# A change to a kernel

A Trainium2 kernel in raw Bass. Each change is traced through the code before it is run; then its result is given, and at the end why.

## The inputs

The reference program's inputs, by name, type and shape:

~~~text
L0_attn_x: float32 [16, 256, 128]
L0_attn_w_attn: float32 [128, 384]
L0_attn_b_attn: float32 [384]
L0_attn_w_proj: float32 [128, 128]
L0_attn_b_proj: float32 [128]
L0_ffn_router_w: float32 [128, 8]
L0_ffn_router_b: float32 [8]
L0_ffn_w1: float32 [8, 128, 1024]
L0_ffn_b1: float32 [8, 1024]
L0_ffn_w2: float32 [8, 512, 128]
L0_ffn_b2: float32 [8, 128]
L1_attn_Wq: float32 [128, 128]
L1_attn_Wk: float32 [128, 128]
L1_attn_Wv: float32 [128, 128]
L1_attn_Wo: float32 [128, 128]
L1_attn_gn_weight: float32 [128]
L1_attn_gn_bias: float32 [128]
L1_ffn_wqkv: float32 [2, 128, 1536]
L1_ffn_q_scale: float32 [2, 64]
L1_ffn_k_scale: float32 [2, 64]
L1_ffn_wo: float32 [2, 512, 128]
L1_ffn_ln_g: float32 [2, 128]
L1_ffn_ln_b: float32 [2, 128]
L1_ffn_w1: float32 [2, 128, 682]
L1_ffn_b1: float32 [2, 682]
L1_ffn_w2: float32 [2, 341, 128]
L1_ffn_b2: float32 [2, 128]
~~~

## The kernel

This version passes the check below. Parts that the changes do not touch are left out, as marked.

~~~python
import numpy as np
from contextlib import ExitStack
from dataclasses import dataclass
from typing import Callable
import concourse.bass as bass
from concourse import mybir
F32 = mybir.dt.float32
BF16 = mybir.dt.bfloat16
ACT = mybir.ActivationFunctionType
ALU = mybir.AluOpType
AX = mybir.AxisListType
P = 128
B, T = 16, 256
N = B * T
# ... lines 15 to 19 left out
LN_EXP = "natural_log_exp_and_others"
# ... lines 21 to 26 left out
def ds(start, size):
    return bass.ds(start, size)
# ... lines 29 to 35 left out
def stage_sems(nc, g, ctx, stage):
# ... lines 37 to 39 left out
    before = g.past_sems
    g.past, g.past_sems = own, sems
    def sem(name):
        sems.append(own.enter_context(nc.semaphore(f"{stage}{g.n}_{name}")))
        return sems[-1]
# ... lines 45 to 57 left out
def nothing(eng):
# ... lines 59 to 88 left out
def local_attention(nc, g, sem, room, layer, prev, load_table=True):
    U = B * CH
# ... lines 91 to 93 left out
    sq, t1, t2, tS, t3, lnn, rn, qk, v, hT = (room[x] for x in ("sq", "t1", "t2", "tS", "t3", "lnn", "rn", "qk", "v", "hT"))
    nm, ls, rl, pr, pt, oT = (room[x] for x in ("nm", "ls", "rl", "pr", "pt", "oT"))
    h_zero, h_low, h_ready, proj_ready, sq_ready = sem("h_zero"), sem("h_low"), sem("h_ready"), sem("proj_ready"), sem("sq_ready")
    shuffled, ts_ready, summed, ss_ready, ln_ready = sem("shuffled"), sem("ts_ready"), sem("summed"), sem("ss_ready"), sem("ln_ready")
# ... lines 98 to 100 left out
    mm = nc.tensor.matmul
# ... lines 102 to 228 left out
    def scalar(act):
        if load_table:
            act.preload_act_table_set(LN_EXP)
        def body(i):
            for s, b, k, j in steps(i):
                u = s - 3
                if runs(u, U):
# ... lines 236 to 238 left out
                    for h in range(2):
                        for t in range(2):
                            ins = act.activation(pr[:, (j - 3) % 2, h, t * P:(t + 1) * P], s_ps[h][:, t * P:(t + 1) * P], ACT.Exp,
                                                 bias=nm[:, (j - 3) % 2, h, t:t + 1], accum_out=ls[:, (j - 3) % 2, h, t:t + 1])
                    ins.then_inc(p_ready, 1)
                if runs(s, U):
# ... lines 245 to 247 left out
                    act.activation(sq[:, j % 2, :], qk_ps[:, :], ACT.Square).then_inc(sq_ready, 1)
                u = s - 4
                if runs(u, U):
# ... lines 251 to 253 left out
                    act.activation(pt[:, j % 2, 1, :], pt_ps[1][:, 0:T], ACT.Copy).then_inc(pt_high, 1)
                u = s - 1
                if runs(u, U):
# ... lines 257 to 262 left out
                    act.activation(v[WIN:P, c, 2, :], v_ps[WIN:P, 0:P], ACT.Copy).then_inc(v_ready, 1)
                u = s - 1
                if runs(u, U):
# ... lines 266 to 268 left out
                    act.activation(lnn[:, :], ss_ps[:, :], ACT.Ln, scale=float(2 ** 20), bias=g.tiny[:, 0:1]).then_inc(ln_ready, 1)
                    act.wait_ge(ln_ready, u + 1)
                    if at_least(u, 1):
                        act.wait_ge(qk_ready, u)
                    act.activation(rn[:, :], lnn[:, :], ACT.Exp, scale=-0.5, bias=g.tiny[:, 1:2]).then_inc(rn_ready, 1)
        rounds(act, 1, B // 2, 1, body)
    def vector(dve):
        def body(i):
            for s, b, k, j in steps(i):
                u = s - 2
                if runs(u, U):
# ... lines 280 to 283 left out
                    dve.scalar_tensor_tensor(qk[:, j % 2, :], rn[:, :], 1e12, t3[:, j % 2, :], ALU.min, ALU.mult).then_inc(qk_ready, 1)
# ... lines 285 to 296 left out
                if runs(s, U):
                    if at_least(s, 1):
                        dve.wait_ge(summed, s)
                    dve.wait_ge(sq_ready, s + 1)
# ... lines 301 to 303 left out
                if runs(u, U):
                    dve.wait_ge(s_ready, u + 1)
                    dve.tensor_reduce(nm[:, j % 2, :, :], g.bank_pair3[:, :, 0:BAND].rearrange("p h (t n) -> p h t n", t=2), AX.X, ALU.max, negate=True).then_inc(nm_ready, 1)
# ... lines 307 to 312 left out
                if j == 0 and runs(b - 2, B):
                    dve.wait_ge(wo_ready, CH * (b - 1))
                    z = tokens(g.z, b - 2)
                    dve.tensor_tensor(z, z_ps, z, ALU.add).then_inc(z_ready, 1)
        rounds(dve, 1, B // 2, 1, body)
    def there(eng, s):
        eng.wait_ge(z_ready, 2 * s + 2)
    def free(eng, bank):
        last = ((shuffled, U), (ln_ready, U), (o_ready, U), (p_ready, U), (p_ready, U), (pt_low, U), (pt_high, U), (z_ready, B))
        eng.wait_ge(*last[bank])
    return Stage(sync=nothing, tensor=tensor, scalar=scalar, vector=vector, gpsimd=gpsimd, there=there, free=free)
def pair_order(pos):
    quadrant, lane = pos // 32, pos % 32
    return 16 * quadrant + np.where(lane < 16, lane, LD // 2 + lane - 16)
def constants():
    f = {}
    eye = np.eye(P, dtype=np.float32)
    f["center"] = eye - np.float32(1 / P)
# ... lines 331 to 337 stand in the diff
    half = np.arange(0, LD, 2, dtype=np.float32)
    inv = (1.0 / np.float32(10000.0) ** (half / np.float32(LD))).astype(np.float32)
    ang = (pos[:, None] * inv[None]).astype(np.float32).astype(np.float64)
    base = ((half + 0.4 * LD) / (1.4 * LD)).astype(np.float64)
    power = (pos - T // 2) / float(WIN // 2)
    sc = base[None] ** power[:, None].astype(np.float64)
    dd = pair_order(ch % LD)
    e = dd % (LD // 2)
    sign = np.where(dd < LD // 2, -1.0, 1.0)[:, None]
    c, s, x = np.cos(ang)[:, e].T, np.sin(ang)[:, e].T * sign, sc[:, e].T
    f["l1_base"] = np.stack([np.concatenate([c * x * 8.0, c / x], 1), np.concatenate([s * x * 8.0, s / x], 1)], 1)
    d8 = ch % SD
    inv8 = (1.0 / np.float32(10000.0) ** (np.arange(0, SD, 2, dtype=np.float32) / np.float32(SD))).astype(np.float32)
    ang8 = (pos[:, None] * inv8[None]).astype(np.float32).astype(np.float64)
    c, s = np.cos(ang8)[:, d8 // 2].T, np.sin(ang8)[:, d8 // 2].T * np.where(d8 % 2 == 0, -1.0, 1.0)[:, None]
    r8 = SD ** -0.5
    f["l0_tab"] = np.stack([np.concatenate([c * r8, c], 1), np.concatenate([s * r8, s], 1)], 1)
    c, s = np.cos(ang8)[:, d8 % 4].T, np.sin(ang8)[:, d8 % 4].T * np.where(d8 < 4, -1.0, 1.0)[:, None]
    gam = 1.0 - 2.0 ** (-5.0 - (ch // SD)[:, None])
    up, down = gam ** pos[None].astype(np.float64) * r8, gam ** -pos[None].astype(np.float64)
# ... lines 358 to 371 stand in the diff
    q, n = np.arange(P)[:, None], np.arange(P)[None]
    own_first = np.where((q < WIN) & (n >= WIN), P + q - n, q - n)
    b["band_q"] = np.where((np.concatenate([q - n, own_first], 1) >= 0) & (np.concatenate([q - n, own_first], 1) <= WIN), 0, MASKED)
    f = {k: np.ascontiguousarray(v.reshape(P, -1), np.float32) for k, v in f.items()}
    b = {k: v.reshape(P, -1) for k, v in b.items()}
    return f, b
def layer_norm(nc, g, sem, room, src, dst, center, mean, shift=False, gain=None, bias=None, load=None, begin=None, prev=None, load_table=True):
    W = 2 * T
    U = N // W
    NB = 4
    LAG = 2
    sq, lnv, rstd = (room[x] for x in ("norm_sq", "norm_lnv", "norm_rstd"))
    h_zero, h_low, h_ready, c_ready, sq_ready = sem("h_zero"), sem("h_low"), sem("h_ready"), sem("c_ready"), sem("sq_ready")
    var_ready, ln_ready, r_ready, normed_ready, done = sem("var_ready"), sem("ln_ready"), sem("r_ready"), sem("normed_ready"), sem("done")
    cb, vb = g.bank[0:NB], g.bank[NB:2 * NB]
    loads, empty, arrived = begin if begin is not None else (None, None, None)
    def part(x, s):
        return x[:, s * W:(s + 1) * W]
# ... lines 390 to 410 left out
    def tensor(pe):
        for s in range(U + 1):
            if s < U:
# ... lines 414 to 422 left out
                if s >= NB:
                    pe.wait_ge(normed_ready, s - NB + 1)
                nc.tensor.matmul(cb[s % NB], center, part(dst if shift else src, s), start=True, stop=True).then_inc(c_ready, 1)
            u = s - 1
            if u >= 0:
                pe.wait_ge(sq_ready, u + 1)
                if u < NB and prev is not None:
                    prev.free(pe, NB + u)
                if u >= NB:
                    pe.wait_ge(ln_ready, u - NB + 1)
                nc.tensor.matmul(vb[u % NB], mean, sq[:, u % NB, :], start=True, stop=True).then_inc(var_ready, 1)
    def scalar(act):
        if load_table:
            act.preload_act_table_set(LN_EXP)
        for s in range(U + LAG):
            u = s - LAG
            if u >= 0:
                act.wait_ge(var_ready, u + 1)
                if u >= 2:
                    act.wait_ge(r_ready, u - 1)
                act.activation(lnv[:, u % 2, :], vb[u % NB], ACT.Ln, bias=g.tiny[:, 2:3]).then_inc(ln_ready, 1)
            if s < U:
                act.wait_ge(c_ready, s + 1)
                if s >= NB:
                    act.wait_ge(var_ready, s - NB + 1)
                act.activation(sq[:, s % NB, :], cb[s % NB], ACT.Square).then_inc(sq_ready, 1)
            if u >= 0:
                act.wait_ge(ln_ready, u + 1)
                if u >= NB:
                    act.wait_ge(normed_ready, u - NB + 1)
                act.activation(rstd[:, u % NB, :], lnv[:, u % 2, :], ACT.Exp, scale=-0.5).then_inc(r_ready, 1)
    def vector(dve):
        for u in range(U):
            dve.wait_ge(r_ready, u + 1)
            dve.tensor_tensor(part(dst, u), cb[u % NB], rstd[:, u % NB, :], ALU.mult).then_inc(normed_ready, 1)
            if gain is not None:
                dve.wait_ge(normed_ready, u + 1)
# ... lines 460 to 468 left out
def norm_room(ctx, nc, g):
    W = 2 * T
    shapes = dict(norm_sq=[P, 4, W], norm_lnv=[P, 2, W], norm_rstd=[P, 4, W])
    return {k: ctx.enter_context(nc.sbuf_tensor(f"{k}{g.n}", v, F32)) for k, v in shapes.items()}
def norm_alone(nc, g, src, dst, center, mean, gain=None, bias=None, begin=None, at_end=nothing):
    with ExitStack() as ctx:
        g.n += 1
        sem, past_sems = stage_sems(nc, g, ctx, "ln")
        norm = layer_norm(nc, g, sem, norm_room(ctx, nc, g), src, dst, center, mean, gain=gain, bias=bias, begin=begin)
        in_one_block(nc, past_sems, [norm])
def gated_ffn(nc, g, sem, room, layer, last, prev):
    W = 2 * T
    U = N // W
# ... lines 482 to 487 left out
    def part(x, s):
        return x[:, ds(s * W, W)] if not isinstance(s, int) else x[:, s * W:(s + 1) * W]
# ... lines 490 to 545 left out
        if bank in down_bank:
# ... lines 547 to 550 left out
def attended_layers(nc, g, late):
    W = 2 * T
    with ExitStack() as ctx:
        g.n += 1
        sem, past_sems = stage_sems(nc, g, ctx, "l1")
        def of(name):
            return lambda x: sem(f"{name}_{x}")
        def sb(name, shape):
            return ctx.enter_context(nc.sbuf_tensor(f"l1{g.n}_{name}", shape, F32))
# ... lines 560 to 562 left out
        room = {k: sb(k, v) for k, v in shapes.items()}
        at = 0
# ... lines 565 to 574 left out
def project_residual(nc, g, w, bias):
    W = 2 * T
    U = N // W
    with ExitStack() as ctx:
        g.n += 1
        sem, past_sems = stage_sems(nc, g, ctx, "pj")
        out_ready, x_ready = sem("out_ready"), sem("x_ready")
        block = ctx.enter_context(nc.Block())
        def part(x, s):
            return x[:, ds(s * W, W)] if not isinstance(s, int) else x[:, s * W:(s + 1) * W]
# ... lines 585 to 609 left out
TRI = 384
def small_head_softmax(nc, g, w, tab, bias):
    U = B * EACH
# ... lines 613 to 617 left out
    with ExitStack() as ctx:
        g.n += 1
        def sb(name, shape, dt=F32):
            return ctx.enter_context(nc.sbuf_tensor(f"ss{g.n}_{name}", shape, dt))
        sem, past_sems = stage_sems(nc, g, ctx, "ss")
        hT = sb("hT", [P, T])
        xb = sb("xb", [P, 2 * T])
        turn = sb("turn", [P, 2 * T])
# ... lines 626 to 633 left out
        t1, t2 = (g.z[:, 8 * TRI + n * 2 * T:8 * TRI + (n + 1) * 2 * T] for n in range(2))
# ... lines 635 to 639 left out
        mm = nc.tensor.matmul
# ... lines 641 to 646 left out
        def place(k, e, lag):
            n = (EACH * k + e - lag) % (2 * EACH)
            return n // EACH, n % EACH
# ... lines 650 to 721 left out
        def _(pool):
# ... lines 723 to 727 left out
            def total(b, k):
# ... lines 729 to 753 left out
        def _(act):
# ... lines 755 to 773 left out
            def body(i):
                for s, b, k, e in steps(i):
                    u = s - 1
                    if runs(u, U):
# ... lines 778 to 781 left out
                        for t, (c0, c1) in enumerate(((0, P), (P, TRI))):
                            for h in range(2):
                                ins = act.activation(pr[:, ee % SLOTS, h, c0:c1], s_ps[ee % 2][h][:, c0:c1], ACT.Exp,
                                                     bias=nm[:, ee % 2, t, h:h + 1], accum_out=ls[:, ee % 2, t, h:h + 1])
# ... lines 786 to 860 left out
def retention(nc, g, w, tab):
# ... lines 862 to 866 left out
    with ExitStack() as ctx:
        g.n += 1
        def sb(name, shape, dt=F32):
            return ctx.enter_context(nc.sbuf_tensor(f"re{g.n}_{name}", shape, dt))
        sem, past_sems = stage_sems(nc, g, ctx, "re")
        hT = sb("hT", [P, T])
        turn = sb("turn", [P, 2 * T])
# ... lines 874 to 880 left out
        t1 = sb("t1", [P, 2 * T])
# ... lines 882 to 887 left out
        mm = nc.tensor.matmul
# ... lines 889 to 963 left out
        def _(pool):
            def carry(b):
                if at_least(b, 1):
                    pool.wait_ge(vp_ready, b)
                pool.tensor_copy(hT[:, :], tokens(g.hn, b)).then_inc(h_ready, 1)
                pool.wait_ge(h_ready, b + 1)
            def rotate(b, k):
                pool.wait_ge(turned, b + 1)
                pool.tensor_tensor(t2[:, :], turn[:, :], tab[:, 1, :], ALU.mult).then_inc(t2_ready, 1)
# ... lines 973 to 975 left out
                pool.tensor_tensor(qk[:, k, :], t1[:, :], t2[:, :], ALU.add).then_inc(qk_ready, 1)
# ... lines 977 to 989 left out
        def _(act):
            def values(b, k):
# ... lines 992 to 998 left out
                act.activation(vn[:, :], v_ps[:, 0:P], ACT.Copy).then_inc(v_ready, 1)
            def keys(b, k, jj):
# ... lines 1001 to 1003 left out
                act.activation(kz[:, k, jj, :], qk[:, k, T:2 * T], ACT.Copy, scale=g.own8[:, jj:jj + 1]).then_inc(kz_ready, 1)
            def keys_by_token(b):
# ... lines 1006 to 1008 left out
                act.activation(kt[:, :], kt_ps, ACT.Copy).then_inc(kt_ready, 1)
            def body(i):
                for s, b, k, r in steps(i):
                    if r == 0:
                        if runs(b, B):
                            keys_by_token(b)
                        if runs(b - 1, B):
                            act.wait_ge(ol_ready, b)
                            act.activation(tokens(g.hn, b - 1), ol[1 - k][:, 0:T], ACT.Copy).then_inc(out_ready, 1)
# ... lines 1018 to 1028 left out
        def _(dve):
            def rotate(b):
# ... lines 1031 to 1034 left out
                dve.stream_shuffle(turn[:, :], head_ps, [lane ^ 4 for lane in range(32)]).then_inc(turned, 1)
            def state(b, k):
# ... lines 1037 to 1039 left out
                dve.scalar_tensor_tensor(st[:, k, :], st_ps, float(SD), g.head_mean, ALU.mult, ALU.mult).then_inc(st_ready, 1)
            def body(i):
                for s, b, k, r in steps(i):
                    if runs(b, B):
# ... lines 1044 to 1046 left out
                        for jl in range(2):
                            dve.tensor_tensor(pr[:, r, jl, :, :], g.bank_quad3[:, :, jl * T:(jl + 1) * T], g.tri_01.unsqueeze(1).to_broadcast([P, 4, T]), ALU.mult).then_inc(p_ready, 1)
                    if r == 0 and runs(b, B):
                        state(b, k)
                    if r == 1 and runs(b + 2, B):
                        rotate(b + 2)
            rotate(0)
            rotate(1)
# ... lines 1055 to 1149 stand in the diff
            link(dve.tensor_copy(ends[0][:, :], full[:, :]))
            e, k = 0, 1
            while k < EX:
                dve.tensor_copy(ends[1 - e][:, 0:k], ends[e][:, 0:k])
# ... lines 1154 to 1180 stand in the diff
    UP, DOWN = 2 * FH + 2 * WC, FH + P
    DEEP = 4
    with ExitStack() as ctx:
        g.n += 1
        def sb(name, shape, dt=F32):
            return ctx.enter_context(nc.sbuf_tensor(f"ex{g.n}_{name}", shape, dt))
        sem, past_sems = stage_sems(nc, g, ctx, "ex")
        xb = sb("xb", [P, DEEP, P + 1])
        ids = sb("ids", [P, BLOCKS], mybir.dt.uint32)
# ... lines 1190 to 1193 left out
        xb_ready = [sem(f"xb_ready{k}") for k in range(DEEP)]
# ... lines 1195 to 1197 left out
        xT_ps, xT_ready, up_staged, down_staged, g_ready, a_ready, sg_ready, y_ready, down_ready, out_ready, id_ready = (sem(x) for x in names)
        block = ctx.enter_context(nc.Block())
# ... lines 1200 to 1202 left out
        def scattered(u):
            k = u % DEEP
            return stored[k], 16 * (in_turn[k] * (turn - 1) + u // DEEP + 1)
        def expert_of(eng, u):
            return eng.value_load(g.block_expert[0:1, u:u + 1], min_val=0, max_val=EX - 1)
        @block.sync
        def _(sp):
            for s in range(BLOCKS):
# ... lines 1211 to 1217 stand in the diff
        def _(pool):
            for s in range(BLOCKS + 4):
                if s < BLOCKS:
                    e = expert_of(pool, s)
                    if s >= 2:
                        pool.wait_ge(y_ready, s - 1)
                    pool.tensor_copy(w_up[s % 2], g.l0_w1[:, ds(e * UP, UP)]).then_inc(up_staged, 1)
                    pool.wait_ge(up_staged, s + 1)
                u = s - 4
                if u >= 0:
                    pool.wait_ge(id_ready, u + 1)
                    pool.wait_ge(out_ready, u + 1)
                    pool.indirect_dma_start(out=g.token_y, out_offset=bass.IndirectOffsetOnAxis(ap=ids[:, u:u + 1], axis=0),
                                            in_=out[:, u % DEEP, :], in_offset=None).then_inc(stored[u % DEEP], 16)
# ... lines 1232 to 1234 left out
        def _(pe):
            mm = nc.tensor.matmul
# ... lines 1237 to 1241 left out
            for s in range(BLOCKS + 2):
                if s < BLOCKS:
                    pe.wait_ge(xb_ready[s % DEEP], 16 * (s // DEEP + 1))
                    if s >= 1:
                        pe.wait_ge(xT_ready, s)
                    nc.tensor.transpose(g.bank[0][:, 0:P], xb[:, s % DEEP, 0:P], g.ident32).then_inc(xT_ps, 1)
# ... lines 1248 to 1267 left out
        def _(act):
            for s in range(BLOCKS + 1):
                if s < BLOCKS:
# ... lines 1271 to 1273 left out
                    act.activation(xT[:, s % 2, :], g.bank[0][:, 0:P], ACT.Copy).then_inc(xT_ready, 1)
                u, m = s - 1, (s - 1) % 2
                if u >= 0:
# ... lines 1277 to 1279 left out
                    for c in range(WC):
                        at = 2 * FH + WC + c
# ... lines 1282 to 1284 left out
        def _(dve):
            for s in range(BLOCKS + 3):
                u, m = s - 3, (s - 3) % 2
                if u >= 0:
                    dve.wait_ge(down_ready, u + 1)
                    if u >= DEEP:
                        dve.wait_ge(*scattered(u - DEEP))
                    dve.tensor_tensor(out[:, u % DEEP, :], down_ps[m][:, 0:P], w_down[m][:, FH:DOWN], ALU.add).then_inc(out_ready, 1)
                u, m = s - 1, (s - 1) % 2
                if 0 <= u < BLOCKS:
# ... lines 1295 to 1297 left out
                    dve.tensor_copy(w_down[m], g.l0_w2[:, ds(e * DOWN, DOWN)]).then_inc(down_staged, 1)
# ... lines 1299 to 1304 left out
                if s < BLOCKS:
                    dve.wait_ge(xb_ready[s % DEEP], 16 * (s // DEEP + 1))
                    dve.tensor_copy(ids[:, s:s + 1], xb[:, s % DEEP, P:P + 1].bitcast(mybir.dt.uint32)).then_inc(id_ready, 1)
def collect(nc, g, turn):
    with ExitStack() as ctx:
        g.n += 1
        yt = g.z[:, :].rearrange("p (t c) -> p t c", t=TILES)
        sem, past_sems = stage_sems(nc, g, ctx, "co")
        turned, x_ready = sem("turned"), sem("x_ready")
# ... lines 1314 to 1321 left out
        def _(pe):
            for q in range(TILES // 4):
                pe.wait_ge(g.fetched[q], 16 * turn)
# ... lines 1325 to 1330 left out
        def _(dve):
            for q in range(TILES // 4):
                dve.wait_ge(turned, q + 1)
                x = g.x[:, q * 4 * P:(q + 1) * 4 * P]
                dve.scalar_tensor_tensor(x, g.bank[q % 2], 0.5, x, ALU.mult, ALU.add).then_inc(x_ready, 1)
EARLY = ("l0_w1", "l0_w2")
LATE = ("l1_w", "l1_wo", "l1_w1", "l1_w2")
WEIGHTS = dict(router_w=EX, router_b=EX, l0_w1=EX * (2 * FH + 2 * FH // P), l0_w2=EX * (FH + P),
               l0_w=3 * P, l0_qkv_b=3, l0_wp=P, l0_bp=1, r1_w=3 * P, r1_wo=P, r1_gain=1, r1_bias=1,
               l1_w=2 * 3 * CH * P, l1_wo=2 * CH * P, l1_s=2 * 4, l1_gain=2, l1_bias=2, l1_w1=2 * 2 * HID, l1_b1=2 * 6, l1_w2=2 * 3 * P, l1_b2=2)
def split_columns(t, sizes):
    out, at = {}, 0
    for name, n in sizes.items():
        out[name] = t[:, at:at + n]
        at += n
# ... lines 1346 to 1352 stand in the diff
    f, b = ({k: v.shape[1] for k, v in c.items()} for c in (f, b))
    with ExitStack() as ctx:
        def sb(name, shape, dt=F32):
            return ctx.enter_context(nc.sbuf_tensor(name, shape, dt))
        cf, cb, wt = sb("cf", [P, sum(f.values())]), sb("cb", [P, sum(b.values())], BF16), sb("wt", [P, sum(sizes(COMMON).values())])
        n_early, n_late = (sum(sizes(x).values()) for x in (EARLY, LATE))
        big = sb("big", [P, max(n_early, n_late)])
        c32, c16 = split_columns(cf, f), split_columns(cb, b)
        w = {**split_columns(wt, sizes(COMMON)), **split_columns(big, sizes(EARLY)), **split_columns(big, sizes(LATE))}
        g = Shared()
        g.center = c32["center"]
        g.mean = c32["mean"]
        g.head64 = c32["head64"]
        g.ones = c32["ones"]
        g.tiny = c32["tiny"]
        g.l1_base = c32["l1_base"]
        g.l0_tab = c32["l0_tab"]
# ... lines 1370 to 1376 stand in the diff
        g.own8 = c32["own8"]
        g.row_of = c32["row_of"]
        g.spare = c32["spare"]
        g.block_of = c32["block_of"]
        g.ident = c16["ident"]
        g.tri_q = c16["tri_q"]
        g.band_q = c16["band_q"]
        g.router_w = w["router_w"]
        g.router_b = w["router_b"]
# ... lines 1386 to 1402 left out
        g.l1_w2 = w["l1_w2"]
        g.l1_b2 = w["l1_b2"]
        psum = ctx.enter_context(nc.psum_tensor("psum", [P, 8, 512], F32))
        g.bank = [psum[:, k, :] for k in range(8)]
        g.bank_pair2, g.bank_pair3, g.bank_pair4 = (psum[:, k:k + 2, :] for k in range(2, 5))
# ... lines 1408 to 1413 stand in the diff
        g.l1_wqkv = [g.l1_w[:, l * 3 * CH * P:(l + 1) * 3 * CH * P].rearrange("p (n c k) -> p n c k", n=3, c=CH) for l in range(2)]
        g.l1_wo = [g.l1_wo[:, l * CH * P:(l + 1) * CH * P].rearrange("p (c k) -> p c k", c=CH) for l in range(2)]
        g.l1_tab = [tabs[:, l].rearrange("p a q n -> p a (q n)") for l in range(2)]
        g.l1_w1 = [g.l1_w1[:, l * 2 * HID:(l + 1) * 2 * HID] for l in range(2)]
# ... lines 1418 to 1432 stand in the diff
                sp.dma_start(g.x[:, q * N // 4:(q + 1) * N // 4], x_in[:, q * N // 4:(q + 1) * N // 4]).then_inc(x_there[q], 16)
# ... lines 1434 to 1454 stand in the diff
            if s % 2 == 0:
                pe.wait_ge(x_there[s // 2], 16)
        def scaled_tabs(dve):
            for l in range(2):
                for a in range(2):
                    for q in range(2):
                        n = l * 4 + a * 2 + q
                        ins = dve.tensor_scalar(tabs[:, l, a, q, :], base[:, a, q * T:(q + 1) * T], g.l1_s[:, n:n + 1], None, ALU.mult)
            ins.then_inc(g.tabled, 1)
        g.scaled_tabs = scaled_tabs
        g.sent = ctx.enter_context(nc.semaphore("sent"))
        g.scattered = [ctx.enter_context(nc.semaphore(f"scattered{k}")) for k in range(4)]
        g.fetched = [ctx.enter_context(nc.semaphore(f"fetched{q}")) for q in range(TILES // 4)]
# ... lines 1468 to 1477 stand in the diff
            norm_alone(nc, g, g.x, g.hn, g.center, g.mean)
            small_head_softmax(nc, g, g.l0_w.rearrange("p (n c) -> p n c", n=3), l0_tab, g.l0_qkv_b)
            project_residual(nc, g, g.l0_wp, g.l0_bp)
        def l1_ffn():
            late = (big[:, 0:n_late], late_in, g.late_loaded) if not g.late_there else None
            g.late_there = True
            attended_layers(nc, g, late)
        def l1_attn():
            norm_alone(nc, g, g.x, g.hn, g.center, g.mean)
            retention(nc, g, g.r1_w.rearrange("p (n c) -> p n c", n=3), r1_tab)
            norm_alone(nc, g, g.hn, g.hn, g.head_center, g.head_mean, gain=g.r1_gain, bias=g.r1_bias)
# ... lines 1489 to 1493 left out
        stored = ctx.enter_context(nc.semaphore("out_stored"))
# ... lines 1495 to 1501 left out
def lay_out(x):
# ... lines 1503 to 1511 left out
    ch = np.arange(P)
# ... lines 1513 to 1531 left out
        wl.append(np.stack([m.reshape(P, CH, P) for m in (q[:, turned], k[:, turned], v)], 1).reshape(P, -1))
        for order in (own, other):
# ... lines 1534 to 1563 left out
~~~

## The check

Each version is built for the chip and then run in the instruction-level simulator with its race detector on. The run must end, and the outputs must be finite and agree with the reference within bounds. A version can fail by a data race, a semaphore race, a deadlock, NaN or inf, wrong values, a read of memory that it has not written, or a refusal by the build. The simulator fills memory that was never written with NaN and refuses most reads of bytes that still belong to an earlier tile.

## Change 1, to the kernel above

~~~diff
--- before.py
+++ after.py
@@ -331,7 +331,6 @@
     f["mean"] = np.full((P, P), 1 / P, np.float32)
     ch = np.arange(P)
     f["tiny"] = np.tile(np.array([1e-18, 10 * np.log(2.0), EPS, 0], np.float32), (P, 1))
-    f["spare"] = N + np.arange(P)[:, None] * BLOCKS + np.arange(BLOCKS)[None]
     f["head64"] = (ch[:, None] // LD == ch[None] // LD).astype(np.float32)
     f["ones"] = np.ones((P, P), np.float32)
     pos = np.arange(T, dtype=np.float32)
@@ -358,14 +357,17 @@
     f["r1_tab"] = np.stack([np.concatenate([c * up, c * down], 1), np.concatenate([s * up, s * down], 1)], 1)
     f["head_center"] = eye - (ch[:, None] // SD == ch[None] // SD) / SD
     f["head_mean"] = (ch[:, None] // SD == ch[None] // SD) / SD
-    f["before"] = (ch[:, None] < ch[None]).astype(np.float32)
     b = {}
+    b["before"] = (ch[:, None] < ch[None]).astype(np.float32)
+    b["ones16"] = np.ones((P, P), np.float32)
     b["ident"] = eye
     f["ident32"] = eye
     seen = np.triu(np.ones((P, P)))
     f["tri_01"] = np.concatenate([seen, seen], 1)
     f["own8"] = (ch[:, None] % 32 // SD == np.arange(4)[None]).astype(np.float32)
     b["tri_q"] = (1 - seen.T) * MASKED
+    f["spare"] = N + np.arange(2 * EX - 1)[None] * P + np.arange(P)[:, None]
+    f["region"] = np.tile(np.arange(EX) * (REGION // P), (P, 1))
     f["row_of"] = np.arange(P)[:, None] * TILES + np.arange(TILES)[None]
     f["down8"] = np.tile(8.0 - np.arange(8), (P, 1))
     f["block_of"] = np.tile(np.arange(BLOCKS), (P, 1))
@@ -1055,95 +1057,191 @@
             rounds(dve, 1, B // 2 - 1, 2, body)
 EX, FH = 8, 512
 TILES = N // P
+REGION = N + P
 BLOCKS = TILES + EX - 1
-def route(nc, g, turn):
+def norm_and_route(nc, g, turn, begin=None):
+    W = 2 * T
+    U = N // W
+    PER = W // P
+    NB = 3
+    GROUPS = ((0, 1), (1, 2), (2, 4), (4, 6), (6, 8))
+    ends_with = {u1 - 1: n for n, (u0, u1) in enumerate(GROUPS)}
+    MOST = PER * max(u1 - u0 for u0, u1 in GROUPS)
+    I32 = mybir.dt.int32
+    loads, spare_rows, arrived, rest_there = begin if begin is not None else (None, None, None, nothing)
     with ExitStack() as ctx:
         g.n += 1
         def sb(name, shape, dt=F32):
             return ctx.enter_context(nc.sbuf_tensor(f"ro{g.n}_{name}", shape, dt))
         sem, past_sems = stage_sems(nc, g, ctx, "ro")
-        I32 = mybir.dt.int32
-        logit = sb("logit", [P, TILES, EX])
-        score = sb("score", [P, TILES, EX])
-        onehot = sb("onehot", [P, TILES, EX])
-        run = [sb(f"run{k}", [P, TILES, EX]) for k in range(2)]
-        top = sb("top", [P, TILES])
-        top2 = sb("top2", [P, TILES])
-        full = sb("full", [P, EX])
-        full_i = sb("full_i", [P, EX], I32)
+        room = norm_room(ctx, nc, g)
+        sq, lnv, rstd = (room[x] for x in ("norm_sq", "norm_lnv", "norm_rstd"))
+        logit, score = sb("logit", [P, MOST, EX]), sb("score", [P, MOST, EX])
+        top, top2 = sb("top", [P, MOST]), sb("top2", [P, MOST])
+        onehot = sb("onehot", [P, TILES, EX], BF16)
+        count = sb("count", [P, MOST, EX])
+        taken = sb("taken", [P, len(GROUPS) + 1, EX])
+        added = sb("added", [P, EX])
+        total = sb("total", [P, MOST, EX])
+        pos = sb("pos", [P, MOST])
+        full, full_i = sb("full", [P, EX]), sb("full_i", [P, EX], I32)
         ends = [sb(f"ends{k}", [P, EX]) for k in range(2)]
-        first = sb("first", [P, EX])
-        total = sb("total", [P, TILES, EX])
-        pos = sb("pos", [P, TILES])
-        owner = sb("owner", [P, BLOCKS, EX])
-        owned = sb("owned", [P, BLOCKS])
+        owner, owned, row = sb("owner", [P, BLOCKS, EX]), sb("owned", [P, BLOCKS]), sb("row", [P, BLOCKS])
+        stop = sb("stop", [P, EX], I32)
         xt = sb("xt", [P, TILES, P + 1])
-        logits_ready, onehot_ready, counts_ready, xt_ps, xt_ready, place_ready, step = (sem(x) for x in (
-            "logits_ready", "onehot_ready", "counts_ready", "xt_ps", "xt_ready", "place_ready", "step"))
-        id_ready = sem("id_ready")
+        names = ("c_ready", "sq_ready", "var_ready", "ln_ready", "r_ready", "normed_ready", "xt_ps", "xt_ready", "logits_ready", "logged",
+                 "onehot_ready", "taken_ready", "rank_ready", "rank_read", "place_ready", "stop_ps", "stop_ready", "id_ready", "step")
+        (c_ready, sq_ready, var_ready, ln_ready, r_ready, normed_ready, xt_ps, xt_ready, logits_ready, logged,
+         onehot_ready, taken_ready, rank_ready, rank_read, place_ready, stop_ps, stop_ready, id_ready, step) = (sem(x) for x in names)
         block = ctx.enter_context(nc.Block())
-        lg_ps = g.bank[0][:, 0:TILES * EX].rearrange("p (t e) -> p t e", e=EX)
-        pre_ps = g.bank[1][:, 0:TILES * EX].rearrange("p (t e) -> p t e", e=EX)
-        cnt_ps = g.bank[2][:, 0:TILES * EX].rearrange("p (t e) -> p t e", e=EX)
+        cb, vb = g.bank[0:NB], g.bank[NB:NB + 2]
+        lg_ps, rank_ps = (g.bank[k][:, 0:MOST * EX].rearrange("p (t e) -> p t e", e=EX) for k in (5, 6))
+        xt_bank = g.bank[7]
+        def part(x, s):
+            return x[:, s * W:(s + 1) * W]
         @block.sync
         def _(sp):
+            if begin is not None:
+                loads(sp)
             set_back(sp, past_sems)
+            sp.wait_ge(stop_ready, 1)
+            for e in range(EX):
+                at = sp.value_load(stop[0:1, e:e + 1], min_val=0, max_val=EX * REGION)
+                sp.dma_start(g.sorted_x[ds(at, P), :], g.spare_rows[:, e, :]).then_inc(g.spared, 16)
+            sp.wait_ge(g.spared, 16 * (EX * turn + 1))
             if turn == 1:
                 sp.wait_ge(g.early_there, 16)
                 sp.wait_ge(g.tabled, 1)
         @block.tensor
         def _(pe):
-            for t in range(TILES):
-                ins = nc.tensor.matmul(lg_ps[:, t, :], g.hn[:, t * P:(t + 1) * P], g.router_w, start=(t == 0), stop=(t == TILES - 1), skip_group_check=True)
-            ins.then_inc(logits_ready, 1)
-            def turn_tokens(q):
-                if q >= 4:
-                    pe.wait_ge(xt_ready, q - 3)
-                for k in range(4):
-                    t = 4 * q + k
-                    ins = nc.tensor.transpose(g.bank[3 + q % 4][:, k * P:(k + 1) * P], g.hn[:, t * P:(t + 1) * P], g.ident32)
-                ins.then_inc(xt_ps, 1)
-            for q in range(4):
-                turn_tokens(q)
-            pe.wait_ge(onehot_ready, 1)
-            nc.tensor.matmul(g.bank[1][:, 0:TILES * EX], g.before, onehot[:, :, :].rearrange("p t e -> p (t e)"), start=True, stop=True)
-            nc.tensor.matmul(g.bank[2][:, 0:TILES * EX], g.ones, onehot[:, :, :].rearrange("p t e -> p (t e)"), start=True, stop=True).then_inc(counts_ready, 1)
-            for q in range(4, TILES // 4):
-                turn_tokens(q)
+            mm = nc.tensor.matmul
+            for s in range(U + 5):
+                if s < U:
+                    if begin is not None:
+                        arrived(pe, s)
+                    if s >= NB:
+                        pe.wait_ge(normed_ready, s - NB + 1)
+                    mm(cb[s % NB], g.center, part(g.x, s), start=True, stop=True).then_inc(c_ready, 1)
+                u = s - 1
+                if 0 <= u < U:
+                    pe.wait_ge(sq_ready, u + 1)
+                    if u >= 2:
+                        pe.wait_ge(ln_ready, u - 1)
+                    mm(vb[u % 2], g.mean, sq[:, u % 4, :], start=True, stop=True).then_inc(var_ready, 1)
+                n = ends_with.get(s - 4)
+                if n is not None:
+                    t0, t1 = (PER * u for u in GROUPS[n])
+                    k = t1 - t0
+                    pe.wait_ge(onehot_ready, n + 1)
+                    if n >= 1:
+                        pe.wait_ge(taken_ready, n)
+                        pe.wait_ge(rank_read, n)
+                    mm(rank_ps[:, 0:k, :], g.ones, taken[:, n, :].unsqueeze(1).to_broadcast([P, k, EX]), start=True, stop=False, skip_group_check=True)
+                    mm(rank_ps[:, 0:k, :], g.before, onehot[:, t0:t1, :], start=False, stop=False, skip_group_check=True)
+                    for d in range(1, k):
+                        ins = mm(rank_ps[:, d:k, :], g.ones16, onehot[:, t0:t1 - d, :], start=False, stop=(d == k - 1), skip_group_check=True)
+                    ins.then_inc(rank_ready, 1)
+                u = s - 3
+                if 0 <= u < U:
+                    if u == 0:
+                        rest_there(pe)
+                    pe.wait_ge(normed_ready, u + 1)
+                    if u >= 1:
+                        pe.wait_ge(xt_ready, u)
+                    for k in range(PER):
+                        t = PER * u + k
+                        ins = nc.tensor.transpose(xt_bank[:, k * P:(k + 1) * P], g.hn[:, t * P:(t + 1) * P], g.ident32)
+                    ins.then_inc(xt_ps, 1)
+                    n = [m for m, (u0, u1) in enumerate(GROUPS) if u0 <= u < u1][0]
+                    if n >= 1 and u == GROUPS[n][0]:
+                        pe.wait_ge(logged, n)
+                    for k in range(PER):
+                        t = PER * u + k
+                        at = t - PER * GROUPS[n][0]
+                        ins = mm(lg_ps[:, at, :], g.hn[:, t * P:(t + 1) * P], g.router_w, start=True, stop=True, skip_group_check=True)
+                    ins.then_inc(logits_ready, 1)
+            pe.wait_ge(taken_ready, len(GROUPS))
+            pe.wait_ge(rank_read, len(GROUPS))
+            mm(rank_ps[:, 0, :], g.ones, taken[:, len(GROUPS), :], start=True, stop=True, skip_group_check=True).then_inc(stop_ps, 1)
         @block.scalar
         def _(act):
-            for q in range(TILES // 4):
-                act.wait_ge(xt_ps, q + 1)
-                act.activation(xt[:, 4 * q:4 * q + 4, 0:P], g.bank[3 + q % 4].rearrange("p (t c) -> p t c", t=4), ACT.Copy).then_inc(xt_ready, 1)
+            act.preload_act_table_set(LN_EXP)
+            for s in range(U + 4):
+                u = s - 4
+                if u >= 0:
+                    act.wait_ge(xt_ps, u + 1)
+                    act.activation(xt[:, PER * u:PER * (u + 1), 0:P], xt_bank.rearrange("p (t c) -> p t c", t=PER), ACT.Copy).then_inc(xt_ready, 1)
+                u = s - 2
+                if 0 <= u < U:
+                    act.wait_ge(var_ready, u + 1)
+                    if u >= 2:
+                        act.wait_ge(r_ready, u - 1)
+                    act.activation(lnv[:, u % 2, :], vb[u % 2], ACT.Ln, bias=g.tiny[:, 2:3]).then_inc(ln_ready, 1)
+                if s < U:
+                    act.wait_ge(c_ready, s + 1)
+                    if s >= 4:
+                        act.wait_ge(var_ready, s - 3)
+                    act.activation(sq[:, s % 4, :], cb[s % NB], ACT.Square).then_inc(sq_ready, 1)
+                if 0 <= u < U:
+                    act.wait_ge(ln_ready, u + 1)
+                    if u >= 4:
+                        act.wait_ge(normed_ready, u - 3)
+                    act.activation(rstd[:, u % 4, :], lnv[:, u % 2, :], ACT.Exp, scale=-0.5).then_inc(r_ready, 1)
         @block.vector
         def _(dve):
-            count = [0]
+            links = [0]
             def link(ins):
-                count[0] += 1
+                links[0] += 1
                 ins.then_inc(step, 1)
-                dve.wait_ge(step, count[0])
-            each = lambda x, n=TILES: x.unsqueeze(1).to_broadcast([P, n, EX])
-            one = lambda x, n=TILES: x.unsqueeze(2).to_broadcast([P, n, EX])
-            dve.tensor_copy(xt[:, :, P].bitcast(mybir.dt.uint32), g.row_of).then_inc(id_ready, 1)
-            if turn == 1:
-                g.scaled_tabs(dve)
-            dve.wait_ge(logits_ready, 1)
-            link(dve.tensor_tensor(logit[:, :, :], lg_ps, each(g.router_b), ALU.add))
-            link(dve.reduce_max(top[:, :], logit[:, :, :], AX.X))
-            link(dve.tensor_tensor(score[:, :, :], logit[:, :, :], one(top[:, :]), ALU.is_equal))
-            link(dve.tensor_tensor(score[:, :, :], score[:, :, :], each(g.down8), ALU.mult))
-            link(dve.reduce_max(top2[:, :], score[:, :, :], AX.X))
-            dve.tensor_tensor(onehot[:, :, :], score[:, :, :], one(top2[:, :]), ALU.is_equal).then_inc(onehot_ready, 1)
-            dve.wait_ge(counts_ready, 1)
-            link(dve.tensor_copy(run[0][:, :, :], cnt_ps))
-            cur = 0
-            k = 1
-            while k < TILES:
-                dve.tensor_copy(run[1 - cur][:, 0:k, :], run[cur][:, 0:k, :])
-                link(dve.tensor_tensor(run[1 - cur][:, k:, :], run[cur][:, k:, :], run[cur][:, 0:TILES - k, :], ALU.add))
-                cur, k = 1 - cur, 2 * k
-            inc = run[cur]
-            link(dve.tensor_scalar(full[:, :], inc[:, TILES - 1, :], float(P - 1), None, ALU.add))
+                dve.wait_ge(step, links[0])
+            def choose(n):
+                u0, u1 = GROUPS[n]
+                t0, t1 = PER * u0, PER * u1
+                k = t1 - t0
+                each = lambda x: x.unsqueeze(1).to_broadcast([P, k, EX])
+                one = lambda x: x.unsqueeze(2).to_broadcast([P, k, EX])
+                lg, sc = logit[:, 0:k, :], score[:, 0:k, :]
+                dve.wait_ge(logits_ready, u1)
+                dve.tensor_tensor(lg, lg_ps[:, 0:k, :], each(g.router_b), ALU.add).then_inc(logged, 1)
+                dve.wait_ge(logged, n + 1)
+                link(dve.reduce_max(top[:, 0:k], lg, AX.X))
+                link(dve.tensor_tensor(sc, lg, one(top[:, 0:k]), ALU.is_equal))
+                link(dve.tensor_tensor(sc, sc, each(g.down8), ALU.mult))
+                link(dve.reduce_max(top2[:, 0:k], sc, AX.X))
+                dve.tensor_tensor(onehot[:, t0:t1, :], sc, one(top2[:, 0:k]), ALU.is_equal).then_inc(onehot_ready, 1)
+                link(dve.tensor_tensor(count[:, 0:k, :], sc, one(top2[:, 0:k]), ALU.is_equal))
+                link(dve.reduce_sum(added[:, :], count[:, 0:k, :].rearrange("p t e -> p e t"), AX.X))
+                dve.tensor_tensor(taken[:, n + 1, :], taken[:, n, :], added[:, :], ALU.add).then_inc(taken_ready, 1)
+                dve.wait_ge(taken_ready, n + 1)
+            def place(n):
+                t0, t1 = (PER * u for u in GROUPS[n])
+                k = t1 - t0
+                dve.wait_ge(rank_ready, n + 1)
+                dve.wait_ge(onehot_ready, n + 1)
+                dve.tensor_tensor(total[:, 0:k, :], rank_ps[:, 0:k, :], onehot[:, t0:t1, :], ALU.mult).then_inc(rank_read, 1)
+                dve.wait_ge(rank_read, n + 1)
+                link(dve.reduce_sum(pos[:, 0:k], total[:, 0:k, :], AX.X))
+                dve.tensor_copy(g.place[:, t0:t1], pos[:, 0:k]).then_inc(place_ready, 1)
+                dve.wait_ge(place_ready, n + 1)
+            for s in range(U + 5):
+                u = s - 2
+                if 0 <= u < U:
+                    dve.wait_ge(r_ready, u + 1)
+                    dve.tensor_tensor(part(g.hn, u), cb[u % NB], rstd[:, u % 4, :], ALU.mult).then_inc(normed_ready, 1)
+                if s == 2:
+                    rest_there(dve)
+                    dve.tensor_copy(xt[:, :, P].bitcast(mybir.dt.uint32), g.row_of).then_inc(id_ready, 1)
+                    link(dve.tensor_copy(taken[:, 0, :], g.region))
+                if ends_with.get(s - 4) is not None:
+                    place(ends_with[s - 4])
+                if ends_with.get(s - 3) is not None:
+                    choose(ends_with[s - 3])
+            each = lambda x: x.unsqueeze(1).to_broadcast([P, BLOCKS, EX])
+            one = lambda x: x.unsqueeze(2).to_broadcast([P, BLOCKS, EX])
+            dve.wait_ge(stop_ps, 1)
+            dve.tensor_copy(stop[:, :], rank_ps[:, 0, :]).then_inc(stop_ready, 1)
+            link(dve.scalar_tensor_tensor(full[:, :], g.region, -float(P), rank_ps[:, 0, :], ALU.mult, ALU.add))
+            link(dve.tensor_scalar(full[:, :], full[:, :], float(P - 1), None, ALU.add))
             link(dve.tensor_copy(full_i[:, :], full[:, :]))
             link(dve.tensor_scalar(full_i[:, :], full_i[:, :], 7, None, ALU.arith_shift_right))
             link(dve.tensor_copy(full[:, :], full_i[:, :]))
@@ -1154,27 +1252,29 @@
                 link(dve.tensor_tensor(ends[1 - e][:, k:], ends[e][:, k:], ends[e][:, 0:EX - k], ALU.add))
                 e, k = 1 - e, 2 * k
             end = ends[e]
-            link(dve.tensor_tensor(first[:, :], end[:, :], full[:, :], ALU.subtract))
-            link(dve.tensor_scalar(first[:, :], first[:, :], float(P), None, ALU.mult))
-            link(dve.tensor_tensor(total[:, :, :], pre_ps, inc[:, :, :], ALU.add))
-            link(dve.tensor_tensor(total[:, :, :], total[:, :, :], each(first[:, :]), ALU.add))
-            link(dve.tensor_tensor(total[:, :, :], total[:, :, :], cnt_ps, ALU.subtract))
-            link(dve.tensor_tensor(total[:, :, :], total[:, :, :], onehot[:, :, :], ALU.mult))
-            link(dve.reduce_sum(pos[:, :], total[:, :, :], AX.X))
-            dve.tensor_copy(g.place[:, :], pos[:, :])
-            link(dve.tensor_tensor(owner[:, :, :], one(g.block_of, BLOCKS), each(end[:, :], BLOCKS), ALU.is_ge))
+            link(dve.tensor_tensor(owner[:, :, :], one(g.block_of), each(end[:, :]), ALU.is_ge))
             link(dve.reduce_sum(owned[:, :], owner[:, :, :], AX.X))
             link(dve.tensor_scalar(owned[:, :], owned[:, :], float(EX - 1), None, ALU.min))
-            dve.tensor_copy(g.block_expert[:, :], owned[:, :]).then_inc(place_ready, 1)
+            dve.tensor_copy(g.block_expert[:, :], owned[:, :])
+            link(dve.tensor_scalar(full[:, :], full[:, :], -1.0, float(REGION // P), ALU.mult, ALU.add))
+            link(dve.tensor_tensor(owner[:, :, :], owner[:, :, :], each(full[:, :]), ALU.mult))
+            link(dve.reduce_sum(row[:, :], owner[:, :, :], AX.X))
+            link(dve.tensor_tensor(row[:, :], row[:, :], g.block_of, ALU.add))
+            link(dve.tensor_scalar(row[:, :], row[:, :], float(P), None, ALU.mult))
+            link(dve.tensor_copy(g.block_row[:, :], row[:, :]))
+            if turn == 1:
+                g.scaled_tabs(dve)
         @block.gpsimd
         def _(pool):
-            pool.wait_ge(place_ready, 1)
+            if begin is not None:
+                spare_rows(pool)
             pool.wait_ge(id_ready, 1)
-            pool.wait_ge(g.cleared, 64)
-            for t in range(TILES):
-                pool.wait_ge(xt_ready, t // 4 + 1)
-                pool.indirect_dma_start(out=g.sorted_x, out_offset=bass.IndirectOffsetOnAxis(ap=g.place[:, t:t + 1], axis=0),
-                                        in_=xt[:, t, :], in_offset=None).then_inc(g.sent, 16)
+            for n, (u0, u1) in enumerate(GROUPS):
+                pool.wait_ge(place_ready, n + 1)
+                for t in range(PER * u0, PER * u1):
+                    pool.wait_ge(xt_ready, t // PER + 1)
+                    pool.indirect_dma_start(out=g.sorted_x, out_offset=bass.IndirectOffsetOnAxis(ap=g.place[:, t:t + 1], axis=0),
+                                            in_=xt[:, t, :], in_offset=None).then_inc(g.sent, 16)
             pool.wait_ge(g.sent, 16 * TILES * turn)
 def experts(nc, g, turn):
     WC = FH // P
@@ -1211,7 +1311,8 @@
                 if s >= DEEP:
                     sp.wait_ge(xT_ps, s - DEEP + 1)
                     sp.wait_ge(id_ready, s - DEEP + 1)
-                sp.dma_start(xb[:, s % DEEP, :], g.sorted_x[s * P:(s + 1) * P, :]).then_inc(xb_ready[s % DEEP], 16)
+                at = sp.value_load(g.block_row[0:1, s:s + 1], min_val=0, max_val=EX * REGION + (EX - 2) * P)
+                sp.dma_start(xb[:, s % DEEP, :], g.sorted_x[ds(at, P), :]).then_inc(xb_ready[s % DEEP], 16)
                 if s == DEEP - 1:
                     set_back(sp, past_sems)
         @block.gpsimd
@@ -1346,7 +1447,7 @@
     return out
 def sizes(names):
     return {k: WEIGHTS[k] for k in names}
-FIRST = ("center", "mean", "tiny", "spare")
+FIRST = ("center", "mean", "tiny")
 COMMON = tuple(k for k in WEIGHTS if k not in EARLY + LATE)
 def program(nc, x_in, common_in, early_in, late_in, const_in, const16_in, x_out, phases=None):
     f, b = constants()
@@ -1370,7 +1471,8 @@
         g.r1_tab = c32["r1_tab"]
         g.head_center = c32["head_center"]
         g.head_mean = c32["head_mean"]
-        g.before = c32["before"]
+        g.before, g.ones16 = c16["before"], c16["ones16"]
+        g.region = c32["region"]
         g.ident32 = c32["ident32"]
         g.tri_01 = c32["tri_01"]
         g.down8 = c32["down8"]
@@ -1408,6 +1510,7 @@
         g.bank_quad3 = psum[:, 3:7, :]
         g.x, g.z, g.hn = sb("x", [P, N]), sb("z", [P, N]), sb("hn", [P, N])
         g.place, g.block_expert = sb("place", [P, TILES], mybir.dt.uint32), sb("block_expert", [P, BLOCKS], mybir.dt.int32)
+        g.block_row, g.spare_rows = sb("block_row", [P, BLOCKS], mybir.dt.int32), sb("spare_rows", [P, 2 * EX - 1, P + 1])
         tabs = sb("tabs", [P, 2, 2, 2, 2 * T // 2])
         l0_tab, r1_tab, base = (x.rearrange("p (a n) -> p a n", a=2) for x in (g.l0_tab, g.r1_tab, g.l1_base))
         g.big_rest = big[:, n_late:]
@@ -1418,15 +1521,13 @@
         g.l1_b1 = [g.l1_b1[:, l * 6:(l + 1) * 6] for l in range(2)]
         g.l1_w2 = [g.l1_w2[:, l * 3 * P:(l + 1) * 3 * P].rearrange("p (c k) -> p c k", c=3) for l in range(2)]
         g.l1_b2 = [g.l1_b2[:, l:l + 1] for l in range(2)]
-        g.sorted = [nc.dram_tensor(f"sorted{k}", (BLOCKS * P, P + 1), F32, kind="Internal").ap() for k in range(2)]
-        g.token_y = nc.dram_tensor("token_y", (N + BLOCKS * P, P), F32, kind="Internal").ap()
-        g.cleared = ctx.enter_context(nc.semaphore("cleared"))
-        FULL = N // (P + 1) * (P + 1)
+        g.sorted_x = nc.dram_tensor("sorted_x", (EX * REGION + (EX - 1) * P, P + 1), F32, kind="Internal").ap()
+        g.token_y = nc.dram_tensor("token_y", (N + (2 * EX - 1) * P, P), F32, kind="Internal").ap()
+        g.spared = ctx.enter_context(nc.semaphore("spared"))
         HEAD = sum(f[k] for k in FIRST)
         head_there, loaded, zeroed, named = (ctx.enter_context(nc.semaphore(x)) for x in ("head_there", "loaded", "zeroed", "named"))
         x_there = [ctx.enter_context(nc.semaphore(f"x_there{q}")) for q in range(4)]
         g.early_there, g.tabled = (ctx.enter_context(nc.semaphore(x)) for x in ("early_there", "tabled"))
-        rest = sb("rest", [P, BLOCKS * (P + 1) - FULL])
         def first_loads(sp):
             sp.dma_start(cf[:, 0:HEAD], const_in[:, 0:HEAD]).then_inc(head_there, 16)
             for q in range(4):
@@ -1434,21 +1535,17 @@
             sp.dma_start(wt[:, :], common_in).then_inc(loaded, 16)
             sp.dma_start(cf[:, HEAD:], const_in[:, HEAD:]).then_inc(loaded, 16)
             sp.dma_start(cb[:, :], const16_in).then_inc(loaded, 16)
+            sp.dma_start(big[:, 0:n_early], early_in).then_inc(g.early_there, 16)
             sp.wait_ge(named, 1)
-            for x in g.sorted:
-                flat = x.rearrange("(p n) c -> p (n c)", p=P)
-                sp.dma_start(flat[:, 0:FULL], g.z[:, 0:FULL]).then_inc(g.cleared, 16)
-                sp.dma_start(flat[:, FULL:], rest[:, :]).then_inc(g.cleared, 16)
-            sp.dma_start(big[:, 0:n_early], early_in).then_inc(g.early_there, 16)
-            sp.wait_ge(loaded, 48)
-        def empty_rows(pool):
-            pool.memset(g.z[:, 0:FULL], 0.0)
-            pool.memset(rest[:, :], 0.0).then_inc(zeroed, 1)
+            sp.dma_start(g.sorted_x[EX * REGION:, :].rearrange("(k p) c -> p k c", p=P), g.spare_rows[:, EX:, :]).then_inc(g.spared, 16)
+        def spare_rows(pool):
+            pool.memset(g.spare_rows[:, :, :], 0.0).then_inc(zeroed, 1)
             pool.wait_ge(zeroed, 1)
-            pool.wait_ge(head_there, 16)
-            column = lambda x: x.rearrange("p (r c) -> p r c", c=P + 1)[:, :, P].bitcast(mybir.dt.uint32)
-            pool.tensor_copy(column(g.z[:, 0:FULL]), g.spare[:, 0:FULL // (P + 1)])
-            pool.tensor_copy(column(rest[:, :]), g.spare[:, FULL // (P + 1):]).then_inc(named, 1)
+            pool.wait_ge(loaded, 48)
+            pool.tensor_copy(g.spare_rows[:, :, P].bitcast(mybir.dt.uint32), g.spare).then_inc(named, 1)
+            pool.wait_ge(named, 1)
+        def rest_there(eng):
+            eng.wait_ge(loaded, 48)
         def arrived(pe, s):
             if s == 0:
                 pe.wait_ge(head_there, 16)
@@ -1468,10 +1565,8 @@
         g.moe_turns = 0
         g.late_there, g.late_loaded = False, ctx.enter_context(nc.semaphore("late_loaded"))
         def moe():
-            g.sorted_x = g.sorted[g.moe_turns]
             g.moe_turns += 1
-            norm_alone(nc, g, g.x, g.hn, g.center, g.mean, begin=(first_loads, empty_rows, arrived) if g.moe_turns == 1 else None)
-            route(nc, g, g.moe_turns)
+            norm_and_route(nc, g, g.moe_turns, begin=(first_loads, spare_rows, arrived, rest_there) if g.moe_turns == 1 else None)
             experts(nc, g, g.moe_turns)
             collect(nc, g, g.moe_turns)
         def l0_attn():
~~~

### Trace

**Step 1, the hunks in order.**
- Constants: `spare` becomes [P, 15]; `region` [P, 8] is new; `before` moves to bf16; `ones16` is new.
- `norm_and_route` replaces a norm stage plus `route`. Banks: `cb` 0-2, `vb` 3-4, `lg_ps` 5, `rank_ps` 6, `xt_bank` 7. It has nineteen stage semaphores and two tables, `stop` and `row`.
- `experts`: blocks are loaded from `g.block_row` instead of `s * P`.
- `FIRST` loses `spare`; `g.block_row`, `g.spare_rows`, one `sorted_x` and a smaller `token_y` appear; `rest` and `cleared` go.
- First loads: `early_in` moves earlier, the tail of `sorted_x` is written on `g.spared`, and `sp.wait_ge(loaded, 48)` leaves.
- `moe` calls the merged stage.

**Step 2, constants and head load.** Is the first load still a prefix? The dictionary begins `center`, `mean`, `tiny`, and `HEAD` sums exactly those. `g.ones16`, `g.before` and `g.region` are all bound from tables whose columns come from the same dictionaries. REGION = 4224, so `region` holds 33e on every partition. Summed by `g.ones` over 128 partitions it gives 4224e, an exact fp32 integer.

**Step 3, the removed wait on `loaded`.** Who now covers `cf[:, HEAD:]`, `wt` and `cb`? PE calls `rest_there(pe)` at u = 0 (s = 3), before the first use of `ident32` and `router_w`. The rank matmuls come later, at s = 4. DVE calls it at s = 2, before `g.row_of`, `g.region`, `router_b` and `down8`. Pool waits `loaded` 48 before `g.spare`. ACT reads only `g.tiny`, in the head, and its Ln follows PE's wait on `head_there` through `c_ready` and `var_ready`. Each reader has a line of its own.

**Step 4, norm pipeline and its banks.** U = 8, PER = 4. At s = 3 PE rewrites `cb[0]` after `normed_ready` 1. That multiply waited on `r_ready`, which follows Square on the same bank, so neither ACT nor DVE is still in it. `vb[u % 2]` at u = 2 waits `ln_ready` 1. `sq[s % 4]` at s = 4 waits `var_ready` 1; `rstd` at u = 4 waits `normed_ready` 1; `lnv` at u = 2 waits `r_ready` 1. Bank 7 is rewritten after `xt_ready` u. The last trips, s = 7 and u = 7, follow the same indices.

**Step 5, can the engines lock?** PE trip s needs normed of tile s-3, done in DVE trip s-1. Before that, DVE trip s-2 holds `place` for end s-6 and `choose` for end s-5. Their rank matmuls and logits are issued in PE trip s-2, which is already past. ACT trip s-1 needs c of s-1 and the transpose of s-5, both earlier in PE order. At the tight point s = 4: rank 0 needs `onehot_ready` 1 from DVE trip 3, whose logits came in PE trip 3. Logits of u = 1 need `logged` 1, also from DVE trip 3. Then DVE trip 4 runs place 0 and choose 1. PE trip 5 needs `onehot_ready` 2, `taken_ready` 1 and `rank_read` 1, all from that trip. The last group ends at u = 7: its rank is at s = 11 and its place at s = 11, inside U + 5 = 13. No cycle.

**Step 6, rank arithmetic and PSUM bits.** The group opens with `start=True` over all `0:k` tiles. `before` adds strictly earlier partitions, and trip d adds tiles t0..t1-d into d..k. So tile j receives j-1, ..., 0, each once. Only the opening matmul clears bank 6, and its columns cover every later one, so the accumulation is sound as the Trainium skill's PSUM page describes. The logits in bank 5 all start and never accumulate, and a clear leaves data alone, by that same page. bf16 holds 0 and 1 exactly, and both operands of each bf16 matmul are bf16.

**Step 7, DVE chains.** The `onehot` write does not stop DVE, but `place(n)` waits `onehot_ready` n+1 before reading it and runs before `choose(n+1)` overwrites `sc`. `taken[:, 0]` is linked before PE can see `onehot_ready` 1; later slots have `taken_ready`. `total`, `pos`, `added` and `count` are linked or waited on before reuse. Each instruction has at most one PSUM input, for example `rank_ps` with `onehot`, or `rank_ps` with `g.region`.

**Step 8, block rows.** `full` = -128·33e + stop = the count of expert e, then ceil by shift. `row` = 128·(s + Σ over finished experts of (33 - blocks)), which is 4224e + 128·(s - first). Past the last block all eight owners count: 128·(264 + s - total). The total is at least 32 and s at most 38, so the largest offset is 8·4224 + 6·128. Together with 128 rows, that ends exactly at the tensor's 8·4224 + 7·128. The `max_val` agrees.

**Step 9, unwritten rows of `sorted_x`.** A last partial block reads at most 127 rows after its stop; `sp.dma_start(g.sorted_x[ds(at, P), :], g.spare_rows[:, e, :])` writes 128 there. Region 7 with 4096 tokens ends at 4224, inside. Tail blocks were filled in turn 1. Spare ids run from N to N + 15·128 - 1, inside `token_y`, and no two blocks share a row.

**Step 10, is the spare write ordered with the scatters?** Nothing on Pool waits `g.spared`, so the spare DMAs and the tail DMA can fly beside the scatters. The rows decide: scatters reach 4224e..stop-1, spares stop..stop+127, tail from 8·4224. They are disjoint by the values. Only a detector charging an indirect write with the whole tensor would object, and how it counts that is not printed.

**Step 11, `g.spared`.** Turn 1: 16 + 8·16 = 144 = 16·(8+1). Turn 2 adds 128, giving 272 = 16·17. Only full totals are awaited, so shared counting on one semaphore is harmless. `named` rises once, after the memset and the ids, and both Pool and SP wait on it. Turn 2 reuses `sorted_x`, but turn 1's reads were consumed through `xb_ready`.

**Step 12, space.** Global growth is 7740 + 156 - 4128 - 576 + 512 = 3704 bytes per partition. The merged stage now holds `norm_room` (20480) with `xt` (16512), while several route tables shrink to eight tiles. Late shapes of other stages are left out, so no total can be formed.

**Step 13, weighing.** No fault was met on the printed lines. The riskiest new access is the spare DMA beside the scatters, closed by value through `stop` and the REGION margin of P rows; an unseen space total is the lesser doubt. The forecast is a pass.

Verdict before the run: it passes the check (chance of passing: 81 in 100).

### Result

The version passed the check. It also gave the right result on a Trainium2 chip.

## Why change 1 passed

A near version failed with a data race:

~~~text
RaceCondition: Single-core race (core 0)
WRITE(token_y) without proper synchronization with prior op WRITE(token_y) that updates scattered0 to 160, but this WRITE only waited on scattered0 >= 144. Both are SDMA packets (numbered per (queue, engine) ring, over the whole run, in the order their producers registered them): prior is packet #68 on SWDGE queue 0 (qPoolDynamic) engine 0; current is packet #69 on SWDGE queue 0 (qPoolDynamic) engine 0: same ring (engine 0), but no packet from #68 up to (not including) #69 carries DMB or WB, and a bit on the later packet itself orders nothing before it. Remedy: DMB or WB on the earlier packet  [cut]
[cut]
~~~

From that version to this one:

~~~diff
--- before.py
+++ after.py
@@ -367,5 +367,5 @@
     f["own8"] = (ch[:, None] % 32 // SD == np.arange(4)[None]).astype(np.float32)
     b["tri_q"] = (1 - seen.T) * MASKED
-    f["spare"] = N + np.arange(EX + 1)[None] * P + np.arange(P)[:, None]
+    f["spare"] = N + np.arange(2 * EX - 1)[None] * P + np.arange(P)[:, None]
     f["region"] = np.tile(np.arange(EX) * (REGION // P), (P, 1))
     f["row_of"] = np.arange(P)[:, None] * TILES + np.arange(TILES)[None]
@@ -1261,5 +1261,5 @@
             link(dve.reduce_sum(row[:, :], owner[:, :, :], AX.X))
             link(dve.tensor_tensor(row[:, :], row[:, :], g.block_of, ALU.add))
-            link(dve.tensor_scalar(row[:, :], row[:, :], float(EX * REGION // P), float(P), ALU.min, ALU.mult))
+            link(dve.tensor_scalar(row[:, :], row[:, :], float(P), None, ALU.mult))
             link(dve.tensor_copy(g.block_row[:, :], row[:, :]))
             if turn == 1:
@@ -1312,5 +1312,5 @@
                     sp.wait_ge(xT_ps, s - DEEP + 1)
                     sp.wait_ge(id_ready, s - DEEP + 1)
-                at = sp.value_load(g.block_row[0:1, s:s + 1], min_val=0, max_val=EX * REGION)
+                at = sp.value_load(g.block_row[0:1, s:s + 1], min_val=0, max_val=EX * REGION + (EX - 2) * P)
                 sp.dma_start(xb[:, s % DEEP, :], g.sorted_x[ds(at, P), :]).then_inc(xb_ready[s % DEEP], 16)
                 if s == DEEP - 1:
@@ -1511,5 +1511,5 @@
         g.x, g.z, g.hn = sb("x", [P, N]), sb("z", [P, N]), sb("hn", [P, N])
         g.place, g.block_expert = sb("place", [P, TILES], mybir.dt.uint32), sb("block_expert", [P, BLOCKS], mybir.dt.int32)
-        g.block_row, g.spare_rows = sb("block_row", [P, BLOCKS], mybir.dt.int32), sb("spare_rows", [P, EX + 1, P + 1])
+        g.block_row, g.spare_rows = sb("block_row", [P, BLOCKS], mybir.dt.int32), sb("spare_rows", [P, 2 * EX - 1, P + 1])
         tabs = sb("tabs", [P, 2, 2, 2, 2 * T // 2])
         l0_tab, r1_tab, base = (x.rearrange("p (a n) -> p a n", a=2) for x in (g.l0_tab, g.r1_tab, g.l1_base))
@@ -1522,6 +1522,6 @@
         g.l1_w2 = [g.l1_w2[:, l * 3 * P:(l + 1) * 3 * P].rearrange("p (c k) -> p c k", c=3) for l in range(2)]
         g.l1_b2 = [g.l1_b2[:, l:l + 1] for l in range(2)]
-        g.sorted_x = nc.dram_tensor("sorted_x", (EX * REGION + P, P + 1), F32, kind="Internal").ap()
-        g.token_y = nc.dram_tensor("token_y", (N + (EX + 1) * P, P), F32, kind="Internal").ap()
+        g.sorted_x = nc.dram_tensor("sorted_x", (EX * REGION + (EX - 1) * P, P + 1), F32, kind="Internal").ap()
+        g.token_y = nc.dram_tensor("token_y", (N + (2 * EX - 1) * P, P), F32, kind="Internal").ap()
         g.spared = ctx.enter_context(nc.semaphore("spared"))
         HEAD = sum(f[k] for k in FIRST)
@@ -1538,5 +1538,5 @@
             sp.dma_start(big[:, 0:n_early], early_in).then_inc(g.early_there, 16)
             sp.wait_ge(named, 1)
-            sp.dma_start(g.sorted_x[EX * REGION:, :], g.spare_rows[:, EX, :]).then_inc(g.spared, 16)
+            sp.dma_start(g.sorted_x[EX * REGION:, :].rearrange("(k p) c -> p k c", p=P), g.spare_rows[:, EX:, :]).then_inc(g.spared, 16)
         def spare_rows(pool):
             pool.memset(g.spare_rows[:, :, :], 0.0).then_inc(zeroed, 1)
~~~

The easiest place to break is the blocks no expert owns. The least total is 32 blocks of 39, so up to seven are spare, and each still runs and scatters 128 rows into `token_y`.

In the near version `row` was clamped with `float(EX * REGION // P)` and `ALU.min`. Every unowned block therefore read one tail block and took the same ids from `spare` group 8. Two such scatters write the same `token_y` rows with no wait between them.

The message fits. Slot 0 serves blocks 0, 4, ..., 36, ten in a turn, so `scattered0` at 160 is block 36 of turn 1. The write that had waited only for 144 is likely block 37, which waits on its own slot's semaphore. The message says the same ring orders nothing here, and the Trainium skill's DMA page agrees: two DMAs through one engine are not ordered.

The passing version drops the clamp and gives `spare` `2 * EX - 1` = 15 groups: eight for the experts' partial blocks and seven for the tail. The tail DMA writes `g.spare_rows[:, EX:, :]`, one group per unowned block, so no two scatters of a turn share a row. The greatest offset, `EX * REGION + 6 * P`, matches the new `max_val` and ends exactly at `sorted_x`'s last row.

The trace in hindsight. The forecast was right. Steps 8 and 9 decided it: the tail offset grows with s, and "no two blocks share a row". Step 9 states that without deriving it; the split into eight partial-block groups and seven tail groups supplies the reason.

Step 5 is false in "all from that trip": `taken_ready` 1 comes from `choose(0)` in DVE trip 3, while `onehot_ready` 2 and `rank_read` 1 come from trip 4. The conclusion about deadlock stands. Step 1 undercounts in "two tables, `stop` and `row`": `count`, `taken` and `added` are new in the merged stage as well, which changes nothing in the forecast.

The pass settles step 10's doubt for the simulator: the spare DMAs beside the indirect scatters were not reported. It also settles step 12's: the build found space, though that step rested on left-out shapes.

To carry over. When padding blocks scatter like real ones, give each padding block in flight its own destination rows, or order their writes: count the most padding blocks that can occur and compare with the distinct id groups, looking for a clamp that folds several onto one.
